# A change to a kernel

A Trainium2 kernel in raw Bass. Each change is traced through the code before it is run; then its result is given, and at the end why.

## The inputs

From the reference program:

~~~python
kernel_name = 'mk_early_fusion_embed_d1_tok_img1024_r4_1e73f5'
~~~

The reference program's inputs, by name, type and shape:

~~~text
x: float32 [8, 64, 256, 4]
x_txt: int32 [8, 128]
L0_tok_Wq_w: float32 [64, 64]
L0_tok_Wq_b: float32 [64]
L0_tok_Wk_w: float32 [64, 64]
L0_tok_Wk_b: float32 [64]
L0_tok_Wv_w: float32 [64, 64]
L0_tok_Wv_b: float32 [64]
L0_tok_w_bias: float32 [256, 256]
L0_tok_out_w: float32 [256, 256]
L0_tok_out_b: float32 [256]
L0_tok_ln_g: float32 [256]
L0_tok_ln_b: float32 [256]
L0_tok_local_mask: bool [256, 256]
L0_txt_emb: float32 [8000, 256]
L0_txt_Wq: float32 [4, 256, 256]
L0_txt_Wk: float32 [4, 256, 256]
L0_txt_Wv: float32 [4, 256, 256]
L0_txt_Wc: float32 [4, 256, 256]
L0_txt_W1: float32 [4, 256, 1024]
L0_txt_b1: float32 [4, 1024]
L0_txt_W2: float32 [4, 1024, 256]
L0_txt_b2: float32 [4, 256]
L0_txt_g1: float32 [4, 256]
L0_txt_be1: float32 [4, 256]
L0_txt_g2: float32 [4, 256]
L0_txt_be2: float32 [4, 256]
L0_attn_attention_mask: int32 [4, 1024]
L0_attn_Wq: float32 [256, 256]
L0_attn_bq: float32 [256]
L0_attn_Wqa: float32 [256, 256]
L0_attn_bqa: float32 [256]
L0_attn_Wk: float32 [256, 256]
L0_attn_bk: float32 [256]
L0_attn_Wka: float32 [256, 256]
L0_attn_bka: float32 [256]
L0_attn_Wv: float32 [256, 256]
L0_attn_bv: float32 [256]
L0_attn_gamma: float32 [256]
L0_attn_beta: float32 [256]
L0_ffn_w_g: float32 [256, 8]
L0_ffn_c_fc: float32 [8, 256, 1024]
L0_ffn_c_proj: float32 [8, 1024, 256]
~~~

## The kernel

This version passes the check below. Parts that the changes do not touch are left out, as marked.

~~~python
import concourse.bass as bass
from concourse import mybir
from contextlib import ExitStack
F32 = mybir.dt.float32
I32 = mybir.dt.int32
U32 = mybir.dt.uint32
U8 = mybir.dt.uint8
BF16 = mybir.dt.bfloat16
F32R = mybir.dt.float32r
ACT = mybir.ActivationFunctionType
ALU = mybir.AluOpType
AX = mybir.AxisListType
P = 128
B, F, L_TOK, HT = 8, 64, 256, 4
D = 256
DC = D // P
L_TXT = 128
VOCAB, H, KD, M, LAYERS = 8000, 16, 16, 1024, 4
MC = M // P
TPB = (L_TOK + L_TXT) // P
NT = B * TPB
E, TOPK = 8, 2
# ... lines 23 to 30 left out
START = 64
C_ID, C_TRI, C_STRI, C_ONE = 0, 128, 256, 384
C_EO, C_INV, C_IOTA, C_E960, C_NHALF = 512, 514, 517, 525, 533
C_TRASH = 534
C_PE = C_TRASH + TOPK * NT
C_ME, C_SC, C_EOQ = C_PE + D, C_PE + D + 2, C_PE + D + 4
C_BASE, C_SPARE, C_ROWID = C_EOQ + 2, C_EOQ + 2 + TOPK * E, C_EOQ + 2 + TOPK * E + 15
C_ALL = C_ROWID + NT
# ... lines 39 to 43 left out
    def link(self, ins):
        self.n += 1
        ins.then_inc(self.sem, 1)
        self.eng.wait_ge(self.sem, self.base + self.n)
    def end(self, per):
        assert self.n == per, self.n
def program(nc, a, out):
    with ExitStack() as ctx:
        def sb(name, shape, dt=F32):
            return ctx.enter_context(nc.sbuf_tensor(name, shape, dt))
# ... lines 54 to 59 left out
        K = sb("consts", [P, C_ALL])
        ident = K[:, C_ID:C_ID + P]
        tri = K[:, C_TRI:C_TRI + P]
        stri = K[:, C_STRI:C_STRI + P]
        ones = K[:, C_ONE:C_ONE + P]
        Hs = sb("hidden", [P, NT, D])
        ps = ctx.enter_context(nc.psum_tensor("banks", [P, 8, 512], F32))
        s = dict(nc=nc, a=a, out=out, sem=sem, K=K, ident=ident, tri=tri, stri=stri, ones=ones, Hs=Hs, ps=ps)
# ... lines 68 to 81 left out
        with blk:
            @blk.sync
            def _(sp):
                sp.dma_start(K[:], a["const"]).then_inc(k_ld, 16)
# ... lines 86 to 104 left out
        cut, at = {}, 0
# ... lines 106 to 117 left out
        s["txt_w"] = [dict(qkv=shared(txt_mem, f"w_qkv{p}", [P, DC, 3, D], F32), wc=shared(txt_mem, f"w_c{p}", [P, DC, D], F32), w1=shared(txt_mem, f"w_1{p}", [P, DC, M], F32),
                           w2=shared(txt_mem, f"w_2{p}", [P, MC, D], F32), vec=shared(txt_mem, f"w_vec{p}", [P, 5, D], F32), b1=shared(txt_mem, f"w_b1{p}", [P, MC], F32)) for p in range(2)]
        for f, made in built:
            if f is mid_phase:
                txt_mem.close()
                s["expert_w"] = dict(WS=shared(expert_mem, "w_raw", [P, 2, DC * M], F32),
                                     FC=[shared(expert_mem, f"w_fc_{x}0", [P, DC, M], F32R) for x in ("hi", "lo")],
                                     PJ=[shared(expert_mem, f"w_proj_{x}0", [P, MC, D], F32R) for x in ("hi", "lo")])
# ... lines 126 to 131 left out
def Hst(Hs, tile, c=None):
    x = Hs[:, bass.ds(tile, 1), :].rearrange("p o d -> p (o d)")
    return x if c is None else x[:, c * P:(c + 1) * P]
def load_text_layer(sp, s, lay, p):
# ... lines 136 to 138 left out
    for i, n in enumerate(("Wq", "Wk", "Wv")):
        sp.dma_start(w["qkv"][:, :, i, :], at(n)[bass.ds(lay, 1)].rearrange("o (c p) n -> p (o c) n", p=P)).then_inc(done, 16)
# ... lines 141 to 161 left out
def tok_phase(s, made):
# ... lines 163 to 169 left out
    nc, a, K, ident, Hs, ps, sb = s["nc"], s["a"], s["K"], s["ident"], s["Hs"], s["ps"], s["sb"]
# ... lines 171 to 193 left out
    with blk:
# ... lines 195 to 215 left out
        def _(pool):
# ... lines 217 to 219 left out
            for b in range(B):
                pool.indirect_dma_start(out=Hs[:, b * TPB + 2, :], out_offset=None, in_=a["L0_txt_emb"],
                                        in_offset=bass.IndirectOffsetOnAxis(ap=ids[:, b:b + 1], axis=0)).then_inc(txt["sw_emb"], 16)
            for t in range(B):
                pool.wait_ge(g["tvar_done"], START + t + 1)
                nc.gpsimd.tensor_tensor(out=RS[:, t % 2, :], in0=VE[:, t % 2, :], in1=K[:, C_NHALF:C_NHALF + 1].to_broadcast([P, 2]), op=ALU.pow).then_inc(g["trstd_done"], 1)
        @blk.tensor
        def _(pe):
# ... lines 228 to 242 left out
            def y_columns(t, tt):
                pe.wait_ge(g["y_done"], START + 2 * t + tt + 1)
                pe.wait_ge(g["yt_done"], START + 2 * t + tt)
                for c in range(DC):
                    last = nc.tensor.transpose(ps[:, 6, c * P:(c + 1) * P], Y[:, tt, c * P:(c + 1) * P], ident)
                last.then_inc(g["yt_tr"], 1)
            def out_project(t, tt):
                pe.wait_ge(g["yt_done"], START + 2 * t + tt + 1)
                pe.wait_ge(g["tz_scaled"], START + 2 * t + tt)
                for c in range(DC):
                    last = nc.tensor.matmul(ps[:, 7, 0:D], YT[:, tt, c, :], ow[:, c, :], start=(c == 0), stop=(c == DC - 1))
                last.then_inc(g["o_done"], 1)
            pe.wait_ge(s["consts_loaded"], 16)
            pe.wait_ge(g["tw_load"], START + 16 * 3)
            for i in range(3):
                last = nc.tensor.transpose(ps[0:F, 0, i * F:(i + 1) * F], wraw[:, i, :], ident[0:F, 0:F])
            last.then_inc(g["tw_tr"], 1)
            pe.wait_ge(g["tw_exp"], START + 1)
            for sc in range(2):
                for tc in range(2):
                    last = nc.tensor.transpose(ps[:, 4, sc * 256 + tc * P:sc * 256 + (tc + 1) * P], wb[:, tc, sc * P:(sc + 1) * P], ident)
# ... lines 264 to 270 left out
            for t in range(B):
# ... lines 272 to 276 left out
                out_project(t, 0)
                if t + 1 < B:
                    mix(t + 1, 0)
                out_project(t, 1)
# ... lines 281 to 283 left out
        def _(act):
            def exps(t, lt):
                u = t % 2
                if lt == 0:
                    act.wait_ge(g["mix_done"], START + 2 * t - 2)
                    act.wait_ge(g["tz_scaled"], START + 2 * t - 2)
                act.wait_ge(g["proj_done"], START + 2 * t + lt + 1)
                v = ps[:, 2 * lt:2 * lt + 2, :].rearrange("p b (h f) -> p (b h) f", f=256)
                nc.scalar.activation(EK[:, u, lt, D:2 * D].rearrange("p (h f) -> p h f", f=F), v[:, :, F:2 * F], ACT.Exp)
                nc.scalar.activation(EQ[:, u, lt, :].rearrange("p (h f) -> p h f", f=F), v[:, :, 0:F], ACT.Exp, scale=-1.0)
                nc.scalar.activation(XR[:, u, lt, :].rearrange("p (h f) -> p h f", f=F), v[:, :, 3 * F:4 * F], ACT.Copy).then_inc(g["tokact_done"], 1)
            def columns_out(t, tt):
                act.wait_ge(g["yt_tr"], START + 2 * t + tt + 1)
                act.wait_ge(g["o_done"], START + 2 * t + tt - 1)
                nc.scalar.activation(YT[:, tt, :, :].rearrange("p c n -> p (c n)"), ps[:, 6, 0:D], ACT.Copy).then_inc(g["yt_done"], 1)
# ... lines 299 to 302 left out
            for lt in range(2):
                exps(0, lt)
            for t in range(B):
                if t + 1 < B:
                    exps(t + 1, 0)
                    exps(t + 1, 1)
# ... lines 309 to 311 left out
        def _(dve):
# ... lines 313 to 336 left out
            def norm(t, tt):
# ... lines 338 to 342 left out
                ch.link(nc.vector.tensor_scalar(out=z, in0=z, scalar1=MV[:, u, tt, 0:1], scalar2=RS[:, u, tt:tt + 1], op0=ALU.subtract, op1=ALU.mult))
                ch.link(nc.vector.tensor_tensor(out=z, in0=z, in1=gb[:, 0, :], op=ALU.mult))
                nc.vector.tensor_tensor(out=Hst(Hs, t * TPB + tt), in0=z, in1=gb[:, 1, :], op=ALU.add).then_inc(g["tok_out"], 1)
# ... lines 346 to 351 left out
            nc.vector.tensor_copy(WT[0:F, :, 3 * F:], ident[0:F, None, 0:F].to_broadcast([F, HT, F])).then_inc(g["tw_ready"], 1)
# ... lines 353 to 359 left out
            ic.link(nc.vector.tensor_scalar(out=idn[:], in0=idf[:], scalar1=0.0, scalar2=float(VOCAB), op0=ALU.is_lt, op1=ALU.mult))
            ic.link(nc.vector.tensor_tensor(out=idf[:], in0=idf[:], in1=idn[:], op=ALU.add))
            ic.link(nc.vector.tensor_scalar(out=idf[:], in0=idf[:], scalar1=0.0, scalar2=float(VOCAB - 1), op0=ALU.max, op1=ALU.min))
# ... lines 363 to 373 left out
                norm(t - 1, 1)
                residual(t, 1)
            norm(B - 1, 0)
            norm(B - 1, 1)
def txt_phase(s, made):
# ... lines 379 to 385 stand in the diff
        return {n: sem(n) for n in names}
    g = made
    nc, a, K, ident, Hs, ps, sb = s["nc"], s["a"], s["K"], s["ident"], s["Hs"], s["ps"], s["sb"]
    G = 4
    NS = 8
    STEPS = 2 * LAYERS
    W = s["txt_w"]
    identB = sb("ident_bf", [P, P], BF16)
    SEL = sb("shift_rows", [P, DC, P], BF16)
    hT = sb("hT", [P, DC, G * P])
    QT = sb("qT", [P, DC, G * P])
    Q2 = sb("qT_masked", [P, DC, G, 2, P])
    KT = sb("kT", [P, DC, G * P])
    K2 = sb("kT_masked", [P, DC, G, 2, P])
# ... lines 400 to 406 stand in the diff
    T2 = sb("heads_norm", [P, 16, KD])
    OT = sb("heads_outT", [P, DC, P])
    Z = sb("z1", [P, G, D])
    H1B = sb("h1_b2", [P, 2, G, D])
    h1T = sb("h1T", [P, DC, G * P])
    F1T = sb("ff1T", [P, MC, G * P])
    ST = sb("txt_st", [P, 2, G, 6])
    MV = sb("txt_mv", [P, 2, G, 2])
# ... lines 415 to 421 stand in the diff
        return W[(t // 2) % 2]
    def weights_in(eng, t):
        if t % 2 == 0:
            lay = t // 2
            eng.wait_ge(g[f"w_loaded{lay % 2}"], START + 192 * (lay // 2) + 192)
    blk = nc.Block()
    with blk:
# ... lines 429 to 435 left out
        def _(pool):
            pool.memset(NMP[:], 0.0).then_inc(g["ones_set"], 1)
            pool.memset(VA[:, :, :, :, KD:], 1.0).then_inc(g["ones_set"], 1)
            def rstd1(t, j):
                pool.wait_ge(g["var1_done"], START + G * t + j + 1)
                nc.gpsimd.tensor_tensor(out=RS[:, 0, j:j + 1], in0=VE[:, 0, j:j + 1], in1=K[:, C_NHALF:C_NHALF + 1], op=ALU.pow).then_inc(g["rstd1_done"], 1)
            def add_b2(t, j):
# ... lines 443 to 445 left out
                nc.gpsimd.tensor_tensor(out=H1B[:, t % 2, j, :], in0=Z[:, j, :], in1=w_of(t)["vec"][:, 0, :], op=ALU.add).then_inc(g["h1b_done"], 1)
            def rstd2(t, j):
# ... lines 448 to 450 left out
                nc.gpsimd.tensor_tensor(out=RS[:, 1, j:j + 1], in0=VE[:, 1, j:j + 1], in1=K[:, C_NHALF:C_NHALF + 1], op=ALU.pow).then_inc(g["rstd2_done"], 1)
            for t in range(STEPS):
# ... lines 453 to 464 left out
                add_b2(t, 3)
            for j in range(G):
                rstd2(STEPS - 1, j)
        @blk.tensor
        def _(pe):
# ... lines 470 to 480 stand in the diff
                    weights_in(pe, t)
                pe.wait_ge(g["ht_done"], START + G * t + j + 1)
                pe.wait_ge(g["v_done"], START + G * t + j - 1)
# ... lines 484 to 535 stand in the diff
                pe.wait_ge(g["heads_done"], START + G * t + j + 1)
                pe.wait_ge(g["h1t_done"], START + G * t + j)
                for c in range(DC):
                    last = nc.tensor.matmul(ps[:, BE, 0:D], OT[:, c, :], w_of(t)["wc"][:, c, :], start=(c == 0), stop=(c == DC - 1))
                last.then_inc(g["wc_mm"], 1)
            def h1_columns(t, j):
                pe.wait_ge(g["h1_done"], START + G * t + j + 1)
                for c in range(DC):
                    last = nc.tensor.transpose(ps[:, BE, D + c * P:D + (c + 1) * P], Z[:, j, c * P:(c + 1) * P], ident)
                last.then_inc(g["h1_tr"], 1)
# ... lines 546 to 551 stand in the diff
                    pe.wait_ge(g["ff1_done"], START + MC * t + m - 1)
                for c in range(DC):
                    last = nc.tensor.matmul(ps[:, BD[m % 2], :], w_of(t)["w1"][:, c, m * P:(m + 1) * P], h1T[:, c, :], start=(c == 0), stop=(c == DC - 1))
                last.then_inc(g["ff1_mm"], 1)
            def down(t, j, part):
                if t < 0:
                    return
                if part == 0:
                    pe.wait_ge(g["ff1_done"], START + MC * t + MC)
                    if j >= 2:
                        pe.wait_ge(g["z2_done"], START + G * t + j - 1)
                for m in range(4 * part, 4 * part + 4):
                    last = nc.tensor.matmul(ps[:, BD[j % 2], 0:D], F1T[:, m, j * P:(j + 1) * P], w_of(t)["w2"][:, m, :], start=(m == 0), stop=(m == MC - 1))
                if part == 1:
                    last.then_inc(g["ff2_mm"], 1)
            pe.wait_ge(g["emb_ready"], START + 1)
            pe.wait_ge(g["aids_ready"], START + 1 + DC)
            pe.wait_ge(g["ones_set"], START + 2)
            for j in range(G):
# ... lines 571 to 653 stand in the diff
                down(STEPS - 1, j, 0)
                down(STEPS - 1, j, 1)
        @blk.scalar
# ... lines 657 to 678 stand in the diff
                for x in range(2):
                    act.wait_ge(g["st_mm"], START + 2 * n + x + 1)
                    nc.scalar.activation(PR[:, n % 2, x, :], ps[:, BB + x, :], ACT.Exp).then_inc(g["exp_done"], 1)
            def h1_out(t, j):
                act.wait_ge(g["h1_tr"], START + G * t + j + 1)
                nc.scalar.activation(h1T[:, :, j * P:(j + 1) * P], ps[:, BE, D:2 * D].rearrange("p (c l) -> p c l", c=DC), ACT.Copy).then_inc(g["h1t_done"], 1)
            def relu(t, m):
                if t < 0:
                    return
                act.wait_ge(g["ff1_mm"], START + MC * t + m + 1)
                nc.scalar.activation(F1T[:, m, :], ps[:, BD[m % 2], :], ACT.Relu, bias=w_of(t)["b1"][:, m:m + 1]).then_inc(g["ff1_done"], 1)
            for j in range(G):
                h_out(0, j)
            for j in range(G):
# ... lines 693 to 698 stand in the diff
                    weights_in(act, u)
                relu(u, 0)
                shift_out(t, 0)
                relu(u, 1)
                exps(t, 0)
# ... lines 704 to 706 left out
                exps(t, 1)
                relu(u, 4)
                shift_out(t, 2)
                relu(u, 5)
                exps(t, 2)
                relu(u, 6)
# ... lines 713 to 744 stand in the diff
        def _(dve):
            nc.vector.tensor_copy(identB[:], ident).then_inc(g["aids_ready"], 1)
            for c in range(DC):
                nc.vector.tensor_copy(SEL[:, c, :], K[:, C_SC + c:C_SC + c + 1].to_broadcast([P, P])).then_inc(g["aids_ready"], 1)
            dve.wait_ge(g["ones_set"], START + 2)
            dve.wait_ge(g["sw_emb"], 16 * B)
            hv = Hs[:].rearrange("p (b t) d -> p b t d", t=TPB)[:, :, TPB - 1, :]
            nc.vector.tensor_tensor(out=hv, in0=hv, in1=K[:, None, C_PE:C_PE + D].to_broadcast([P, B, D]), op=ALU.add).then_inc(g["emb_ready"], 1)
            ch = Chain(dve, g["txt_chain"])
# ... lines 754 to 772 stand in the diff
                dve.wait_ge(g["heads_read"], START + G * t + j + 1)
                ch.link(nc.vector.reciprocal(RC[:], T1[:, :, KD]))
                ch.link(nc.vector.tensor_tensor(out=T2[:], in0=T1[:, :, 0:KD], in1=RC[:, :, None].to_broadcast([P, 16, KD]), op=ALU.mult))
                dve.wait_ge(g["wc_mm"], START + G * t + j)
                nc.vector.transpose(OT[:].rearrange("p c l -> p (c l)"), T2[:].rearrange("p a k -> p (a k)")).then_inc(g["heads_done"], 1)
# ... lines 778 to 782 left out
            def norm(z, i, j, ga, be, to, count):
                ch.link(nc.vector.tensor_scalar(out=z, in0=z, scalar1=MV[:, i, j, 0:1], scalar2=RS[:, i, j:j + 1], op0=ALU.subtract, op1=ALU.mult))
                ch.link(nc.vector.tensor_tensor(out=z, in0=z, in1=ga, op=ALU.mult))
                nc.vector.tensor_tensor(out=to, in0=z, in1=be, op=ALU.add).then_inc(g[count], 1)
            def residual1(t, j):
# ... lines 788 to 790 left out
                nc.vector.tensor_tensor(out=Z[:, j, :], in0=ps[:, BE, 0:D], in1=Hst(Hs, tile_of(t, j)), op=ALU.add).then_inc(g["z1_done"], 1)
                dve.wait_ge(g["z1_done"], START + G * t + j + 1)
                stats(Z[:, j, :], 0, j, t, "var1_done")
            def norm1(t, j):
                dve.wait_ge(g["rstd1_done"], START + G * t + j + 1)
                norm(Z[:, j, :], 0, j, w_of(t)["vec"][:, 1, :], w_of(t)["vec"][:, 2, :], Z[:, j, :], "h1_done")
            def residual2(t, j):
                if t < 0:
                    return
                dve.wait_ge(g["ff2_mm"], START + G * t + j + 1)
                dve.wait_ge(g["h1b_done"], START + G * t + j + 1)
                z = H1B[:, t % 2, j, :]
                nc.vector.tensor_tensor(out=z, in0=ps[:, BD[j % 2], 0:D], in1=z, op=ALU.add).then_inc(g["z2_done"], 1)
                dve.wait_ge(g["z2_done"], START + G * t + j + 1)
                stats(z, 1, j, t, "var2_done")
            def norm2(t, j):
                if t < 0:
# ... lines 808 to 853 stand in the diff
                    norm2(STEPS - 1, j - 1)
            norm2(STEPS - 1, G - 1)
GROUPS = ((0, 1), (2, 3), (4, 5), (6,), (7,))
ROW = D + 4
C_TOK, C_IDX, C_W0, C_W1 = D, D + 1, D + 2, D + 3
def mid_phase(s, made):
# ... lines 860 to 869 left out
    nc, a, K, ident, Hs, ps, sb = s["nc"], s["a"], s["K"], s["ident"], s["Hs"], s["ps"], s["sb"]
# ... lines 871 to 875 left out
    SCALE = float(D) ** -0.5
# ... lines 877 to 906 left out
    NM = sb("a_negmax", [P, 2, TPB])
# ... lines 908 to 927 left out
    KEPT = sb("kept", [P, NG, TOPK])
    SL = sb("slots", [P, NG, TOPK])
# ... lines 930 to 948 left out
    with blk:
        @blk.sync
        def _(sp):
# ... lines 952 to 957 left out
            for n in range(NT):
                sp.wait_ge(g["attn_out"], START + n + 1)
                sp.dma_start(s["acc"][n * P:(n + 1) * P, :], Hs[:, n, :]).then_inc(g["acc_filled"], 16)
            sp.wait_ge(g["acc_filled"], START + 16 * (NT + 1))
        @blk.gpsimd
        def _(pool):
            def rstd1(b):
                pool.wait_ge(g["avar_done"], START + b + 1)
                nc.gpsimd.tensor_tensor(out=RS[:, b % 2, :], in0=VE[:, b % 2, :], in1=K[:, C_NHALF:C_NHALF + 1].to_broadcast([P, TPB]), op=ALU.pow).then_inc(g["arstd_done"], 1)
            def rstd3(b):
                pool.wait_ge(g["var3_done"], START + b + 1)
                nc.gpsimd.tensor_tensor(out=RS3[:], in0=VE3[:], in1=K[:, C_NHALF:C_NHALF + 1].to_broadcast([P, TPB]), op=ALU.pow).then_inc(g["rstd3_done"], 1)
# ... lines 970 to 998 left out
        def _(pe):
            pe.wait_ge(g["aw_load"], START + 16 * 13)
            for mc in range(DC):
                for c in range(DC):
                    last = nc.tensor.transpose(ps[:, 0, mc * D + c * P:mc * D + (c + 1) * P], W[:, c, 0, mc * P:(mc + 1) * P], ident)
# ... lines 1004 to 1016 left out
            def u_columns(n):
# ... lines 1018 to 1025 left out
                for c in range(DC):
                    last = nc.tensor.transpose(ps[:, u_bank(n), c * P:(c + 1) * P], U[:, (n // TPB) % 2, n % TPB, c * P:(c + 1) * P], ident)
                last.then_inc(g["u_tr"], 1)
            def project(n):
# ... lines 1030 to 1032 left out
                for i, bank, count in ((0, B_QA[n % 2], "qa_mm"), (1, B_KV, "kv_mm")):
                    if i == 1:
                        pe.wait_ge(g["keys_done"], START + n)
                    nc.tensor.matmul(ps[:, bank, :], onesB[0:3, :], ROWS[:, i * 2 * D:(i + 1) * 2 * D], start=True, stop=False)
                    for c in range(DC):
                        last = nc.tensor.matmul(ps[:, bank, :], GT[:, j, c, :], W[:, c, 2 * i:2 * i + 2, :].rearrange("p i n -> p (i n)"), start=False, stop=(c == DC - 1))
                    last.then_inc(g[count], 1)
            def running_sum(n, use, src):
                b, j = n // TPB, n % TPB
                bank = sum_bank(n, use)
                for i in range(j):
                    nc.tensor.matmul(ps[:, bank, 0:D], ones, src[:, i, :], start=(i == 0), stop=False)
                return nc.tensor.matmul(ps[:, bank, 0:D], tri, src[:, j, :], start=(j == 0), stop=True)
# ... lines 1046 to 1060 left out
            def mixed_columns(n):
# ... lines 1062 to 1069 left out
                for c in range(DC):
                    last = nc.tensor.transpose(ps[:, m_bank(n), c * P:(c + 1) * P], Mx[:, n % TPB, c * P:(c + 1) * P], ident)
                last.then_inc(g["m_tr"], 1)
            def key_logits(n):
                j, bank = n % TPB, sum_bank(n, 1)
# ... lines 1075 to 1079 left out
                nc.tensor.matmul(ps[:, bank, 0:D], onesB[0:3, :], ROWS[:, 4 * D:5 * D], start=True, stop=False)
                for c in range(DC):
                    last = nc.tensor.matmul(ps[:, bank, 0:D], MT[:, j, c, :], WKA[:, c, :], start=False, stop=(c == DC - 1))
                last.then_inc(g["klog_mm"], 1)
            def x_columns(n):
# ... lines 1085 to 1092 left out
                for c in range(DC):
                    last = nc.tensor.transpose(ps[:, x_bank(n), c * P:(c + 1) * P], X3[:, n, c * P:(c + 1) * P], ident)
# ... lines 1095 to 1148 left out
        def _(act):
            act.wait_ge(g["wqT_tr"], START + 1)
            nc.scalar.activation(WQT[:].rearrange("p c n -> p (c n)"), ps[:, 0, :], ACT.Copy).then_inc(g["wqT_done"], 1)
            def normed(b):
                u = b % 2
                act.wait_ge(g["shift1_done"], START + b + 1)
                for j in range(TPB):
                    if b >= 2:
                        act.wait_ge(g["u_tr"], START + TPB * (b - 2) + j + 1)
                    nc.scalar.activation(U[:, u, j, :], Hst(Hs, TPB * b + j), ACT.Identity, scale=RS[:, u, j:j + 1], bias=SH[:, u, j:j + 1]).then_inc(g["u_done"], 1)
            def columns_out(n):
                act.wait_ge(g["u_tr"], START + n + 1)
                act.wait_ge(g["kv_mm"], START + n - 2)
                for c in range(DC):
                    last = nc.scalar.activation(GT[:, n % TPB, c, :], ps[:, u_bank(n), c * P:(c + 1) * P], ACT.Identity, scale=COL[:, 0, c:c + 1], bias=COL[:, 1, c:c + 1])
                last.then_inc(g["gt_done"], 1)
            def exp1(n):
# ... lines 1166 to 1168 left out
                nc.scalar.activation(E1[:, j, :], ps[:, B_QA[n % 2], D:2 * D], ACT.Exp, bias=NM[:, 0, j:j + 1], accum_out=SM[:, 0, j:j + 1]).then_inc(g["exp1_done"], 1)
            def kv_out(n):
# ... lines 1171 to 1174 left out
                nc.scalar.activation(KV[:, b % 2, j, :], ps[:, B_KV, :], ACT.Copy, scale=K[:, C_INV + j:C_INV + j + 1]).then_inc(g["keys_done"], 1)
            def mixed_out(n):
                act.wait_ge(g["m_tr"], START + n + 1)
                act.wait_ge(g["klog_mm"], START + n - 2)
                nc.scalar.activation(MT[:, n % TPB, :, :].rearrange("p c n -> p (c n)"), ps[:, m_bank(n), 0:D], ACT.Copy).then_inc(g["mt_done"], 1)
            def exp2(n):
# ... lines 1181 to 1183 left out
                nc.scalar.activation(E2[:, j, :], ps[:, sum_bank(n, 1), 0:D], ACT.Exp, bias=NM[:, 1, j:j + 1], accum_out=SM[:, 1, j:j + 1]).then_inc(g["exp2_done"], 1)
            def x_rows(b):
                act.wait_ge(g["shift3_done"], START + b + 1)
                for j in range(TPB):
                    n = TPB * b + j
                    nc.scalar.activation(X3[:, n, 0:D], Hst(Hs, n), ACT.Identity, scale=RS3[:, j:j + 1], bias=SH3[:, j:j + 1]).then_inc(g["x_done"], 1)
            def x_columns_out(n):
# ... lines 1191 to 1193 left out
                nc.scalar.activation(XT[:, n % TPB, :, :].rearrange("p c n -> p (c n)"), ps[:, x_bank(n), 0:D], ACT.Copy).then_inc(g["rt_done"], 1)
# ... lines 1195 to 1198 left out
            def weight_hi(i):
                x, cols = i // 4, slice((i % 4) * 512, (i % 4) * 512 + 512)
                act.wait_ge(xp[f"ew_loaded{x}"], START + 16)
                nc.scalar.activation(first_w[x][0][:, cols], WS[:, x, cols], ACT.Copy).then_inc(g[("fc0_hi", "pj0_hi")[x]], 1)
# ... lines 1203 to 1242 left out
        def _(dve):
# ... lines 1244 to 1247 left out
            def stats1(b):
# ... lines 1249 to 1251 left out
                for j in range(TPB):
                    last = nc.vector.bn_stats(ST[:, u, j, :], Hst(Hs, TPB * b + j))
# ... lines 1254 to 1263 left out
            def row_max1(n):
# ... lines 1265 to 1267 left out
                nc.vector.tensor_reduce(out=NM[:, 0, j:j + 1], in_=ps[:, B_QA[n % 2], D:2 * D], op=ALU.max, axis=AX.X, negate=True).then_inc(g["max1_done"], 1)
# ... lines 1269 to 1280 left out
            def row_max2(n):
                j = n % TPB
                dve.wait_ge(g["klog_mm"], START + n + 1)
                nc.vector.tensor_reduce(out=NM[:, 1, j:j + 1], in_=ps[:, sum_bank(n, 1), 0:D], op=ALU.max, axis=AX.X, negate=True).then_inc(g["max2_done"], 1)
# ... lines 1285 to 1293 left out
            def add_rows(n):
                dve.wait_ge(g["tm_done"], START + n + 1)
                nc.vector.tensor_tensor(out=Hst(Hs, n), in0=TM[:, n % TPB, :], in1=Hst(Hs, n), op=ALU.add).then_inc(g["attn_out"], 1)
            def stats3(b):
                for j in range(TPB):
                    dve.wait_ge(g["attn_out"], START + TPB * b + j + 1)
                    last = nc.vector.bn_stats(ST3[:, j, :], Hst(Hs, TPB * b + j))
# ... lines 1301 to 1311 left out
            def picks(i):
# ... lines 1313 to 1329 left out
                nc.vector.tensor_tensor(out=GAP[:, 0:nt], in0=TP[:, 1, 0:nt], in1=TP[:, 0, 0:nt], op=ALU.subtract).then_inc(g["gap_done"], 1)
# ... lines 1331 to 1344 left out
            def slots(i):
# ... lines 1346 to 1349 left out
                kept, sl = KEPT[:, 0:nt, :], SL[:, 0:nt, :]
# ... lines 1351 to 1365 left out
                nc.vector.tensor_tensor(out=SI[:, t0:t0 + nt, :], in0=sl, in1=kept, op=ALU.subtract).then_inc(g["slots_done"], 1)
# ... lines 1367 to 1394 left out
            nc.vector.scalar_tensor_tensor(out=ROWS[:], in0=BP[:, 2, :], scalar=ident[0:3, 2:3], in1=ROWS[:], op0=ALU.mult, op1=ALU.add).then_inc(g["bias_rows"], 1)
            shift1(1)
            dve.wait_ge(g["zeros_set"], START + 1)
            nc.vector.tensor_copy(Z0[:, :, C_TOK].bitcast(I32), K[:, C_SPARE:C_SPARE + 15]).then_inc(g["zeros_set"], 1)
# ... lines 1399 to 1443 left out
def expert_phase(s, made):
# ... lines 1445 to 1450 left out
    nc, a, K, ident, Hs, ps, sb = s["nc"], s["a"], s["K"], s["ident"], s["Hs"], s["ps"], s["sb"]
    TH = CTN // 2
    WS = s["expert_w"]["WS"]
    FC = [s["expert_w"]["FC"], [sb(f"w_fc_{x}1", [P, DC, M], F32R) for x in ("hi", "lo")]]
    PJ = [s["expert_w"]["PJ"], [sb(f"w_proj_{x}1", [P, MC, D], F32R) for x in ("hi", "lo")]]
# ... lines 1456 to 1465 left out
    STEPS = 2 * E
    PIECES = 4
    PW = DC * M // PIECES
    def piece(n, i):
        if n % 2 == 1 and (n + 1) // 2 < E:
            x, to, which = (n + 1) // 2, FC, 0
        elif n % 2 == 0 and n >= 2:
            x, to, which = n // 2, PJ, 1
# ... lines 1474 to 1479 left out
    with blk:
# ... lines 1481 to 1519 left out
        def _(pe):
# ... lines 1521 to 1542 left out
            def down(n):
                h, e = n % 2, n // 2
                if e == 0:
                    pe.wait_ge(g["w_split1"], START + 1)
                else:
                    pe.wait_ge(g["pj_lo"], START + PIECES * e)
                pe.wait_ge(g["g_split"], START + n * MC + MC)
                for t in range(TH):
                    pe.wait_ge(g["ye_done"], START + n * TH + (t - 1))
                    for m in range(MC):
                        for x, y in PAIRS:
                            last = nc.tensor.matmul(ps[0:CT, 5 + t % 2, 0:D], GH[x][:, h, m, t * CT:(t + 1) * CT], PJ[e % 2][y][:, m, :],
                                                    start=((m, x, y) == (0, 0, 0)), stop=((m, x) == (MC - 1, 1)))
                    last.then_inc(g["down_mm"], 1)
# ... lines 1557 to 1566 left out
        def _(act):
            def weight_hi(n, i):
# ... lines 1569 to 1578 left out
                nc.scalar.activation(hi, raw, ACT.Copy).then_inc(g[("fc_hi", "pj_hi")[which]], 1)
            for n in range(STEPS):
                h = n % 2
                act.wait_ge(g["down_mm"], START + n * TH - TH)
                for m in range(MC):
# ... lines 1584 to 1587 left out
                    nc.scalar.activation(GH[0][:, h, m, :], G4[:, m % 4, :], ACT.Copy).then_inc(g["g_hi"], 1)
# ... lines 1589 to 1596 left out
        def _(dve):
# ... lines 1598 to 1613 left out
            def columns_out(n):
# ... lines 1615 to 1619 left out
                for c in range(DC):
                    dve.wait_ge(g["xt_hi"], START + 2 * n + (c + 1))
                    nc.vector.tensor_tensor(out=XT[1][:, h, c, :], in0=ps[:, c, 0:HALF], in1=XT[0][:, h, c, :].bitcast(F32), op=ALU.subtract).then_inc(g["xt_done"], 1)
            def weight_lo(n, i):
# ... lines 1624 to 1628 left out
                nc.vector.tensor_tensor(out=lo, in0=raw, in1=hi.bitcast(F32), op=ALU.subtract).then_inc(g[("fc_lo", "pj_lo")[which]], 1)
            def split_gelu(n):
                dve.wait_ge(g["down_mm"], START + n * TH - TH)
                for m in range(MC):
                    dve.wait_ge(g["g_hi"], START + n * MC + m + 1)
                    nc.vector.tensor_tensor(out=GH[1][:, n % 2, m, :], in0=G4[:, m % 4, :], in1=GH[0][:, n % 2, m, :].bitcast(F32), op=ALU.subtract).then_inc(g["g_split"], 1)
# ... lines 1635 to 1698 left out
~~~

## The check

Each version is built for the chip and then run in the instruction-level simulator with its race detector on. The run must end, and the outputs must be finite and agree with the reference within bounds. A version can fail by a data race, a semaphore race, a deadlock, NaN or inf, wrong values, a read of memory that it has not written, or a refusal by the build. The simulator fills memory that was never written with NaN and refuses most reads of bytes that still belong to an earlier tile.

## Change 1, to the kernel above

~~~diff
--- before.py
+++ after.py
@@ -379,7 +379,7 @@
     sem = s["sem"]
     if made is None:
         names = ["ids_loaded", "ids_chain", "ids_ready", "sw_emb", "emb_ready", "w_loaded0", "w_loaded1", "aids_ready", "ones_set",
-                 "h_tr", "ht_done", "qk_mm", "q_done", "k_done", "v_mm", "v_done", "s_mm", "shift_done", "shift_tr", "shiftT_done",
+                 "h_tr", "ht_done", "qk_mm", "q_done", "q2_done", "k_done", "k2_done", "v_mm", "v_done", "s_mm", "shift_done", "shift_tr", "shiftT_done",
                  "st_mm", "exp_done", "pv_mm", "heads_read", "heads_done", "wc_mm", "z1_done", "var1_done", "rstd1_done", "h1_done", "h1b_done",
                  "h1_tr", "h1t_done", "ff1_mm", "ff1_done", "ff2_mm", "z2_done", "var2_done", "rstd2_done", "txt_out",
                  "txt_chain", "txt_waited"]
@@ -400,7 +400,7 @@
     VA = sb("v_ones", [P, 2, G, H, 2 * KD])
     NM = sb("neg_max", [P, 8])
     NMP = sb("shift_parts", [P, G, 32], BF16)
-    NMT = sb("shiftT", [P, 2, P], BF16)
+    NMT = sb("shiftT", [P, 2, 2, P], BF16)
     PR = sb("probsT", [P, 2, 2, 512])
     T1 = sb("heads_raw", [P, 16, 32])
     RC = sb("recip", [P, 16])
@@ -415,7 +415,7 @@
     VE = sb("txt_ve", [P, 2, G])
     RS = sb("txt_rs", [P, 2, G])
     BA, BB, BC, BE, BD = 0, 2, 4, 5, (6, 7)
-    BV = (BD[0], BA + 1)
+    BV = (BA, BA + 1)
     def tile_of(t, j):
         return (t % 2) * (G * TPB) + j * TPB + 2
     def w_of(t):
@@ -470,11 +470,11 @@
             def h_columns(t, j):
                 if t >= 2:
                     pe.wait_ge(g["txt_out"], START + G * (t - 2) + j + 1)
-                    if j == 0:
-                        pe.wait_ge(g["z2_done"], START + G * (t - 2) + G)
-                pe.wait_ge(g["ht_done"], START + G * t + j)
+                    if j < 2:
+                        pe.wait_ge(g["z2_done"], START + G * (t - 2) + 3 + j)
+                pe.wait_ge(g["ht_done"], START + G * t + j - 1)
                 for c in range(DC):
-                    last = nc.tensor.transpose(ps[:, BD[1], c * P:(c + 1) * P], Hst(Hs, tile_of(t, j), c), ident)
+                    last = nc.tensor.transpose(ps[:, BD[j % 2], c * P:(c + 1) * P], Hst(Hs, tile_of(t, j), c), ident)
                 last.then_inc(g["h_tr"], 1)
             def v_rows(t, j):
                 if j == 0:
@@ -484,52 +484,78 @@
                 for c in range(DC):
                     last = nc.tensor.matmul(ps[:, BV[j % 2], 0:D], hT[:, c, j * P:(j + 1) * P], w_of(t)["qkv"][:, c, 2, :], start=(c == 0), stop=(c == DC - 1))
                 last.then_inc(g["v_mm"], 1)
-            def qk_columns(t, dc):
-                pe.wait_ge(g["v_done"], START + G * t + G)
-                pe.wait_ge(g["ht_done"], START + G * t + G)
-                for i, bank in ((1, BA + dc), (0, BD[dc])):
-                    for c in range(DC):
-                        last = nc.tensor.matmul(ps[:, bank, :], w_of(t)["qkv"][:, c, i, dc * P:(dc + 1) * P], hT[:, c, :], start=(c == 0), stop=(c == DC - 1))
-                    last.then_inc(g["qk_mm"], 1)
-            def scores(t, sl):
-                j, p = sl // 2, sl % 2
-                if sl == 0:
-                    pe.wait_ge(g["q_done"], START + 2 * t + 2)
-                    pe.wait_ge(g["k_done"], START + 2 * t + 2)
+            def k_columns(t, dc):
+                if dc == 0:
+                    pe.wait_ge(g["v_done"], START + G * t + G)
+                    pe.wait_ge(g["ht_done"], START + G * t + G)
+                    if t > 0:
+                        pe.wait_ge(g["exp_done"], START + 2 * NS * t)
                 for c in range(DC):
-                    for x in range(2):
-                        r = 32 * (2 * p + x)
-                        last = nc.tensor.matmul(ps[:, BA + x, c * 256:(c + 1) * 256], QT[r:r + 32, c, j * P:(j + 1) * P],
-                                                K2[r:r + 32, c, j, :, :].rearrange("p e l -> p (e l)"), start=True, stop=True)
+                    last = nc.tensor.matmul(ps[:, BB + dc, :], w_of(t)["qkv"][:, c, 1, dc * P:(dc + 1) * P], hT[:, c, :], start=(c == 0), stop=(c == DC - 1))
+                last.then_inc(g["qk_mm"], 1)
+            def q_columns(t, dc):
+                for c in range(DC):
+                    last = nc.tensor.matmul(ps[:, BD[dc], :], w_of(t)["qkv"][:, c, 0, dc * P:(dc + 1) * P], hT[:, c, :], start=(c == 0), stop=(c == DC - 1))
+                last.then_inc(g["qk_mm"], 1)
+            def score(t, sl, i):
+                j, c, r = sl // 2, sl % 2, 32 * i
+                return nc.tensor.matmul(ps[:, BA + i % 2, (i // 2) * 256:(i // 2 + 1) * 256], QT[r:r + 32, c, j * P:(j + 1) * P],
+                                        K2[r:r + 32, c, j, :, :].rearrange("p e l -> p (e l)"), start=True, stop=True)
+            def scores_upper(t, sl):
+                if sl < 2:
+                    pe.wait_ge(g["q_done"], START + 2 * t + sl + 1)
+                    pe.wait_ge(g["k2_done"], START + 2 * t + sl + 1)
+                for i in (2, 3):
+                    score(t, sl, i)
+            def scores_lower(t, sl):
+                for i in (0, 1):
+                    last = score(t, sl, i)
                 last.then_inc(g["s_mm"], 1)
+            def score_by_key(t, sl, i):
+                j, c, r = sl // 2, sl % 2, 32 * i
+                nc.tensor.matmul(ps[:, BB + i % 2, (i // 2) * 256:(i // 2 + 1) * 256], KT[r:r + 32, c, j * P:(j + 1) * P],
+                                 Q2[r:r + 32, c, j, :, :].rearrange("p e l -> p (e l)"), start=True, stop=False)
+            def shift(t, sl, i):
+                c, r = sl % 2, 32 * i
+                return nc.tensor.matmul(ps[:, BB + i % 2, (i // 2) * 256:(i // 2 + 1) * 256], SEL[r:r + 32, c, :],
+                                        NMT[r:r + 32, sl % 2, :, :].rearrange("p e l -> p (e l)"), start=False, stop=True)
             def shift_columns(t, sl):
                 pe.wait_ge(g["shift_done"], START + NS * t + sl + 1)
                 nc.tensor.transpose(ps[:, BA, 0:P // 2].bitcast(BF16), NMP[:].rearrange("p b r -> p (b r)"), identB[:]).then_inc(g["shift_tr"], 1)
-            def scores_by_key(t, sl):
-                j, p, n = sl // 2, sl % 2, NS * t + sl
+            def slot(t, sl):
+                n = NS * t + sl
                 pe.wait_ge(g["shiftT_done"], START + n + 1)
-                for c in range(DC):
-                    for x in range(2):
-                        r = 32 * (2 * p + x)
-                        nc.tensor.matmul(ps[:, BB + x, c * 256:(c + 1) * 256], KT[r:r + 32, c, j * P:(j + 1) * P],
-                                         Q2[r:r + 32, c, j, :, :].rearrange("p e l -> p (e l)"), start=True, stop=False)
-                    for x in range(2):
-                        r = 32 * (2 * p + x)
-                        last = nc.tensor.matmul(ps[:, BB + x, c * 256:(c + 1) * 256], SEL[r:r + 32, c, :],
-                                                NMT[r:r + 32, :, :].rearrange("p e l -> p (e l)"), start=False, stop=True)
-                        if c == DC - 1:
-                            last.then_inc(g["st_mm"], 1)
+                if sl < 2:
+                    pe.wait_ge(g["q2_done"], START + 2 * t + sl + 1)
+                if sl == 0:
+                    pe.wait_ge(g["k2_done"], START + 2 * t + 2)
+                    pe.wait_ge(g["k_done"], START + 2 * t + 2)
+                else:
+                    pe.wait_ge(g["exp_done"], START + 2 * n)
+                for i in (0, 1):
+                    score_by_key(t, sl, i)
+                if sl + 1 < NS:
+                    scores_upper(t, sl + 1)
+                for i in (0, 1):
+                    shift(t, sl, i)
+                if sl > 0:
+                    values(t, sl - 1)
+                if sl + 1 < NS:
+                    scores_lower(t, sl + 1)
+                for i in (2, 3):
+                    score_by_key(t, sl, i)
+                for i in (2, 3):
+                    shift(t, sl, i).then_inc(g["st_mm"], 1)
             def values(t, sl):
-                j, p, n = sl // 2, sl % 2, NS * t + sl
+                j, c, n = sl // 2, sl % 2, NS * t + sl
                 pe.wait_ge(g["heads_read"], START + G * t + j)
                 pe.wait_ge(g["v_done"], START + G * t + j + 1)
                 pe.wait_ge(g["exp_done"], START + 2 * n + 2)
-                for b in range(4):
-                    for x in range(2):
-                        i = 2 * p + x
-                        c, e = b // 2, b % 2
+                for e in range(2):
+                    for i in range(4):
+                        b = 2 * (i // 2) + e
                         to = ps[32 * i:32 * i + 32, BC, c * 256:(c + 1) * 256].rearrange("p (q e l) -> p q e l", e=2, l=32)[:, :, e, :]
-                        last = nc.tensor.matmul(to, VA[:, t % 2, j, c * 8 + 2 * i + e, :], PR[:, n % 2, x, b * P:(b + 1) * P].rearrange("p (q l) -> p q l", l=32),
+                        last = nc.tensor.matmul(to, VA[:, t % 2, j, c * 8 + 2 * i + e, :], PR[:, n % 2, i % 2, b * P:(b + 1) * P].rearrange("p (q l) -> p q l", l=32),
                                                 start=True, stop=True, tile_position=(0, 32 * i))
                 last.then_inc(g["pv_mm"], 1)
             def out_project(t, j):
@@ -546,6 +572,8 @@
             def up(t, m):
                 if t < 0:
                     return
+                if m < 2:
+                    pe.wait_ge(g["q2_done"], START + 2 * (t + 1) + m + 1 if t + 1 < STEPS else START + 2 * STEPS)
                 if m == 0:
                     pe.wait_ge(g["h1t_done"], START + G * t + G)
                 if m >= 2:
@@ -571,83 +599,75 @@
                 h_columns(0, j)
             for j in range(G):
                 v_rows(0, j)
-            for dc in range(DC):
-                qk_columns(0, dc)
-            scores(0, 0)
+            k_columns(0, 0)
+            q_columns(0, 0)
+            k_columns(0, 1)
+            scores_upper(0, 0)
+            q_columns(0, 1)
+            scores_lower(0, 0)
             for t in range(STEPS):
                 u = t - 1
                 up(u, 0)
                 shift_columns(t, 0)
                 up(u, 1)
-                scores_by_key(t, 0)
-                scores(t, 1)
+                slot(t, 0)
                 up(u, 2)
-                values(t, 0)
                 shift_columns(t, 1)
                 up(u, 3)
-                scores_by_key(t, 1)
-                scores(t, 2)
+                slot(t, 1)
                 up(u, 4)
-                values(t, 1)
                 shift_columns(t, 2)
                 up(u, 5)
-                scores_by_key(t, 2)
-                scores(t, 3)
-                out_project(t, 0)
+                slot(t, 2)
                 up(u, 6)
-                values(t, 2)
                 shift_columns(t, 3)
                 up(u, 7)
-                scores_by_key(t, 3)
-                scores(t, 4)
+                slot(t, 3)
+                out_project(t, 0)
                 down(u, 0, 0)
-                values(t, 3)
-                h1_columns(t, 0)
                 shift_columns(t, 4)
                 down(u, 0, 1)
-                scores_by_key(t, 4)
-                scores(t, 5)
+                slot(t, 4)
+                down(u, 1, 0)
+                shift_columns(t, 5)
+                h1_columns(t, 0)
+                down(u, 1, 1)
+                slot(t, 5)
                 out_project(t, 1)
-                down(u, 1, 0)
-                values(t, 4)
-                shift_columns(t, 5)
-                down(u, 1, 1)
-                scores_by_key(t, 5)
-                scores(t, 6)
                 down(u, 2, 0)
-                values(t, 5)
-                h1_columns(t, 1)
                 shift_columns(t, 6)
                 down(u, 2, 1)
-                scores_by_key(t, 6)
-                scores(t, 7)
-                out_project(t, 2)
+                slot(t, 6)
                 down(u, 3, 0)
                 down(u, 3, 1)
-                values(t, 6)
                 more = t + 1 < STEPS
                 shift_columns(t, 7)
+                h1_columns(t, 1)
+                slot(t, 7)
                 if more:
                     h_columns(t + 1, 0)
-                scores_by_key(t, 7)
-                if more:
                     h_columns(t + 1, 1)
                     v_rows(t + 1, 0)
+                out_project(t, 2)
+                if more:
                     h_columns(t + 1, 2)
                     v_rows(t + 1, 1)
                 values(t, 7)
-                h1_columns(t, 2)
                 if more:
                     h_columns(t + 1, 3)
                     v_rows(t + 1, 2)
                     v_rows(t + 1, 3)
+                h1_columns(t, 2)
+                if more:
+                    k_columns(t + 1, 0)
                 out_project(t, 3)
                 if more:
-                    qk_columns(t + 1, 0)
-                    qk_columns(t + 1, 1)
+                    q_columns(t + 1, 0)
+                    k_columns(t + 1, 1)
+                    scores_upper(t + 1, 0)
+                    q_columns(t + 1, 1)
+                    scores_lower(t + 1, 0)
                 h1_columns(t, 3)
-                if more:
-                    scores(t + 1, 0)
             for m in range(MC):
                 up(STEPS - 1, m)
             for j in range(G):
@@ -657,22 +677,21 @@
         def _(act):
             def h_out(t, j):
                 act.wait_ge(g["h_tr"], START + G * t + j + 1)
-                nc.scalar.activation(hT[:, :, j * P:(j + 1) * P], ps[:, BD[1], 0:D].rearrange("p (c l) -> p c l", c=DC), ACT.Copy).then_inc(g["ht_done"], 1)
+                nc.scalar.activation(hT[:, :, j * P:(j + 1) * P], ps[:, BD[j % 2], 0:D].rearrange("p (c l) -> p c l", c=DC), ACT.Copy).then_inc(g["ht_done"], 1)
             def v_out(t, j):
                 act.wait_ge(g["v_mm"], START + G * t + j + 1)
                 nc.scalar.activation(VA[:, t % 2, j, :, 0:KD], ps[:, BV[j % 2], 0:D].rearrange("p (h k) -> p h k", k=KD), ACT.Copy).then_inc(g["v_done"], 1)
             def q_out(t, dc):
                 act.wait_ge(g["qk_mm"], START + 4 * t + 2 * dc + 2)
-                nc.scalar.activation(QT[:, dc, :], ps[:, BD[dc], :], ACT.Copy, scale=float(KD) ** -0.5)
+                nc.scalar.activation(QT[:, dc, :], ps[:, BD[dc], :], ACT.Copy, scale=float(KD) ** -0.5).then_inc(g["q_done"], 1)
+            def q_masked(t, dc):
                 for e in range(2):
                     last = nc.scalar.activation(Q2[:, dc, :, e, :], ps[:, BD[dc], :].rearrange("p (g l) -> p g l", g=G), ACT.Copy, scale=K[:, C_EOQ + e:C_EOQ + e + 1])
-                last.then_inc(g["q_done"], 1)
+                last.then_inc(g["q2_done"], 1)
             def shift_out(t, sl):
-                p = sl % 2
                 act.wait_ge(g["shift_tr"], START + NS * t + sl + 1)
                 for e in range(2):
-                    last = nc.scalar.activation(NMT[64 * p:64 * p + 64, e, :], ps[64 * p:64 * p + 64, BA, 0:P // 2].bitcast(BF16), ACT.Copy,
-                                                scale=K[64 * p:64 * p + 64, C_ME + e:C_ME + e + 1])
+                    last = nc.scalar.activation(NMT[:, sl % 2, e, :], ps[:, BA, 0:P // 2].bitcast(BF16), ACT.Copy, scale=K[:, C_ME + e:C_ME + e + 1])
                 last.then_inc(g["shiftT_done"], 1)
             def exps(t, sl):
                 n = NS * t + sl
@@ -693,6 +712,8 @@
                 v_out(0, j)
             for dc in range(DC):
                 q_out(0, dc)
+            for dc in range(DC):
+                q_masked(0, dc)
             for t in range(STEPS):
                 u = t - 1
                 if u >= 0:
@@ -713,32 +734,34 @@
                 shift_out(t, 3)
                 relu(u, 7)
                 exps(t, 3)
-                h1_out(t, 0)
                 shift_out(t, 4)
                 exps(t, 4)
                 shift_out(t, 5)
+                h1_out(t, 0)
                 exps(t, 5)
-                h1_out(t, 1)
                 shift_out(t, 6)
                 exps(t, 6)
                 more = t + 1 < STEPS
                 shift_out(t, 7)
+                h1_out(t, 1)
+                exps(t, 7)
                 if more:
                     h_out(t + 1, 0)
-                exps(t, 7)
-                if more:
                     h_out(t + 1, 1)
                     v_out(t + 1, 0)
                     h_out(t + 1, 2)
                     v_out(t + 1, 1)
-                h1_out(t, 2)
-                if more:
                     h_out(t + 1, 3)
                     v_out(t + 1, 2)
                     v_out(t + 1, 3)
-                    for dc in range(DC):
-                        q_out(t + 1, dc)
+                h1_out(t, 2)
+                if more:
+                    q_out(t + 1, 0)
+                    q_masked(t + 1, 0)
+                    q_out(t + 1, 1)
                 h1_out(t, 3)
+                if more:
+                    q_masked(t + 1, 1)
             for m in range(MC):
                 relu(STEPS - 1, m)
         @blk.vector
@@ -754,19 +777,20 @@
             ch.begin(0)
             def k_out(t, dc):
                 dve.wait_ge(g["qk_mm"], START + 4 * t + 2 * dc + 1)
-                kt = ps[:, BA + dc, :].rearrange("p (g l) -> p g l", g=G)
-                nc.vector.tensor_copy(KT[:, dc, :], ps[:, BA + dc, :])
+                kt = ps[:, BB + dc, :].rearrange("p (g l) -> p g l", g=G)
                 for e in range(2):
                     last = nc.vector.tensor_scalar(out=K2[:, dc, :, e, :], in0=kt, scalar1=K[:, C_EO + e:C_EO + e + 1], scalar2=None, op0=ALU.mult)
-                last.then_inc(g["k_done"], 1)
+                last.then_inc(g["k2_done"], 1)
+            def k_plain(t, dc):
+                nc.vector.tensor_copy(KT[:, dc, :], ps[:, BB + dc, :]).then_inc(g["k_done"], 1)
             def row_max(t, sl):
-                p = sl % 2
+                c = sl % 2
                 dve.wait_ge(g["s_mm"], START + NS * t + sl + 1)
                 ch.link(nc.vector.tensor_reduce(out=NM[:], in_=ps[:, BA:BA + 2, :].rearrange("p b (i l) -> p (b i) l", i=4), op=ALU.max, axis=AX.X, negate=True))
-                parts = NMP[:, 2 * p:2 * p + 2, 0:8].rearrange("p b (i x) -> p b i x", x=2)
-                nm = NM[:].rearrange("p (b i) -> p b i", b=2)
-                ch.link(nc.vector.tensor_copy(parts[:, :, :, 0], nm))
-                nc.vector.tensor_tensor(out=parts[:, :, :, 1], in0=nm, in1=parts[:, :, :, 0], op=ALU.subtract).then_inc(g["shift_done"], 1)
+                parts = NMP[:, :, 4 * c:4 * c + 4].rearrange("p (h b) (e x) -> p b h e x", b=2, x=2)
+                nm = NM[:].rearrange("p (b h e) -> p b h e", b=2, h=2)
+                ch.link(nc.vector.tensor_copy(parts[:, :, :, :, 0], nm))
+                nc.vector.tensor_tensor(out=parts[:, :, :, :, 1], in0=nm, in1=parts[:, :, :, :, 0], op=ALU.subtract).then_inc(g["shift_done"], 1)
             def heads_out(t, j):
                 dve.wait_ge(g["pv_mm"], START + NS * t + 2 * j + 2)
                 nc.vector.transpose(T1[:].rearrange("p a l -> p (a l)"), ps[:, BC, :]).then_inc(g["heads_read"], 1)
@@ -808,46 +832,50 @@
                     return
                 dve.wait_ge(g["rstd2_done"], START + G * t + j + 1)
                 norm(H1B[:, t % 2, j, :], 1, j, w_of(t)["vec"][:, 3, :], w_of(t)["vec"][:, 4, :], Hst(Hs, tile_of(t, j)), "txt_out")
-            for dc in range(DC):
-                k_out(0, dc)
+            k_out(0, 0)
+            k_plain(0, 0)
             row_max(0, 0)
+            k_out(0, 1)
+            k_plain(0, 1)
             for t in range(STEPS):
                 u = t - 1
                 weights_in(dve, t)
                 row_max(t, 1)
                 row_max(t, 2)
+                row_max(t, 3)
                 heads_out(t, 0)
-                row_max(t, 3)
+                row_max(t, 4)
                 residual1(t, 0)
                 norm1(t, 0)
-                row_max(t, 4)
+                row_max(t, 5)
                 heads_out(t, 1)
                 residual2(u, 0)
-                row_max(t, 5)
+                row_max(t, 6)
                 residual1(t, 1)
+                residual2(u, 1)
                 norm1(t, 1)
                 norm2(u, 0)
-                residual2(u, 1)
-                row_max(t, 6)
+                row_max(t, 7)
+                residual2(u, 2)
+                residual2(u, 3)
                 heads_out(t, 2)
-                residual2(u, 2)
                 norm2(u, 1)
-                row_max(t, 7)
                 residual1(t, 2)
-                residual2(u, 3)
+                norm2(u, 2)
                 norm1(t, 2)
-                norm2(u, 2)
                 norm2(u, 3)
                 heads_out(t, 3)
                 more = t + 1 < STEPS
+                if more:
+                    k_out(t + 1, 0)
                 residual1(t, 3)
                 if more:
-                    k_out(t + 1, 0)
+                    k_plain(t + 1, 0)
                 norm1(t, 3)
                 if more:
+                    row_max(t + 1, 0)
                     k_out(t + 1, 1)
-                if more:
-                    row_max(t + 1, 0)
+                    k_plain(t + 1, 1)
             for j in range(G):
                 residual2(STEPS - 1, j)
                 if j:
~~~

### Trace

1. The diff, hunk by hunk.
- Semaphores `q2_done` and `k2_done` are added.
- `NMT` grows from [P,2,P] to [P,2,2,P] BF16, 512 bytes more per partition.
- `BV` moves from banks (6,1) to (0,1).
- `h_columns` alternates banks 6 and 7, with waits `z2_done` at `3 + j` and `ht_done` at `j - 1`.
- Scores, keyed scores, shift and values now take `c = sl % 2` with four row groups i. K columns move to banks 2 and 3.
- `up` gains a `q2_done` wait.
- The PE, ACT and DVE schedules are reordered.
- ACT splits `q_out` and `q_masked`. `shift_out` covers all partitions.
- DVE splits `k_out` and `k_plain`. `row_max` gets new `NMP` indexing.

2. Layout of the shifts. Score i goes to bank `BA + i % 2`, columns `(i // 2) * 256`, holding (e, l). `NM` is therefore (b, h, e) with i = 2h + b. `parts` takes group (h b), columns `4c + 2e + x`. The old layout wrote `0:8` as ((c,e), x), the same column numbers, so `SEL[:, c]` and the `C_ME` masks select the same rows. Could stale columns of the other c leak in? They are finite (`NMP` is memset first, `ones_set` waited), and the selection by c that the old code also relied on removes them. The operands have three free dims, within the three-dim patterns of a tensor_tensor.

3. Values. `b = 2*(i//2)+e` and `PR[..., i % 2, b*P]` name columns `(i//2)*256 + e*128` of bank i % 2, which is where `score_by_key` wrote them. Head `c*8+2*i+e` and output columns `c*256` are as before.

4. PSUM bits in banks 2 and 3. The order is key 0, key 1, shift 0, shift 1, then key 2, key 3, shift 2, shift 3. Key 2 starts in bank 2 and clears its bits; is group 0 still open? Shift 0 has already been issued, and the Trainium skill's TensorE page says matmuls start and complete in program order. Group 0 is closed.

5. Row tiles in one bank. The Trainium skill's PSUM page warns that two row tiles writing one bank × quadrant at once collide. Bank 2 gets shift 0 (rows 0) and later key 2 (rows 64). Between them stand `scores_lower` 0 and 1 on row tiles 0 and 1, which must follow shifts 0 and 1 on those tiles, so key 2 starts after them. In bank 0, upper 2 starts about when key 0 does; lower 0 follows key 0 and a whole shift 0 on row tile 0. With `values` present, full-row matmuls also intervene. In the opening, `q_columns(0, 1)` separates upper from lower. This spacing is deliberate, though no semaphore guards slot 0.

6. Banks 0 and 1. `v_rows(t+1, 0)` writes bank 0 after `slot(t, 7)`, which waited for `shiftT_done` n+1, hence for `row_max` and `shift_out`. `k_columns` waits for all `v_done` before the scores reuse them. `row_max(sl+1)` waits for `s_mm`, issued after `shiftT_done` was met. No overlap appears.

7. Banks 2 and 3. `k_columns(t, 0)` waits `exp_done` at 2*NS*t, for t=1 all 16 exps. The qk counts are k0=1, q0=2, k1=3, q1=4; `k_out` waits `2*dc + 1`, `q_out` `2*dc + 2`. Slot 0 waits `k2_done` and `k_done` at 2t+2, so both K banks are read out before key 0 overwrites. Later slots wait `exp_done` at 2n. `st_mm` rises twice per slot, at shift 2 (bank 2 complete) and shift 3.

8. Banks 6 and 7. `h_columns(t+1, 0)` waits z2 count 3 of step t-1, the last reader of bank 6; j=1 waits 4 for bank 7. At t+1=1 there are no downs, and the readers are `q_out` and `q_masked`; slots 0 and 1 waited for `q2_done` 1 and 2. For j=2, `ht_done` at G*t+1 covers `h_out` 0. `up(u, 0)` and `up(u, 1)` wait q2 counts 2t+1 and 2t+2, and the tail waits 2*STEPS=16, the total reached.

9. SBUF reuse. `NMT[:, sl % 2]` is rewritten after `shift_tr` of sl, which PE issues after the shifts of sl-2. `PR[:, n % 2]` is written after st_mm of n, behind values n-2 on PE. `K2` and `QT` writes for c=1 while c=0 is read touch different bytes; the next step's writes wait on `qk_mm`, behind slot 7's reads.

10. Deadlock, middle trip. `slot(t, 3)` holds values 2, which needs `heads_read` G*t+1; DVE runs `heads_out(t, 0)` after `row_max(t, 3)`, whose s_mm comes from slot 2. Slot 5 needs `heads_out(t, 1)`, placed after `row_max(t, 5)`, and values 3 ran in slot 4. Slot 7 needs `heads_out(t, 2)`, after `row_max(t, 7)` and residual2 2 and 3; downs 2 and 3 were issued before. `h1_columns(t, 0)` stands before slot 5, and `norm1(t, 0)` before `row_max(t, 5)`; ACT's `h1_out(t, 0)` precedes exps 5. `h1_columns(t, 1)` matches `h1_out` before exps 7.

11. Deadlock, step end. `h_columns(t+1, 1)` needs `norm2(u, 1)`, before `residual1(t, 2)`. `out_project(t, 2)` precedes h column 2, which needs `norm2(u, 2)` after that residual. `out_project(t, 3)` needs `heads_out(t, 3)`, before `k_out(t+1, 0)`. `row_max(t+1, 0)` precedes `k_out(t+1, 1)`, and lower 0 needs only c=0. `h1_out(t, 3)` precedes `q_masked(t+1, 1)`, and `h1_columns(t, 3)` waits on neither `q2_done` nor `k_out(1)`.

12. Does moving `norm2(u, 2)` ahead of `norm1(t, 2)` deadlock with Pool? It needs `rstd2(u, 2)` queued before any `add_b2(t, 2)` that waits on `norm1(t, 2)`. Pool's loop order is left out. The old DVE order produced var2 of (u,2) before var1 of (t,2), so the early order is natural, but it stays unproved.

13. Weighing. No certain fault is found. The riskiest new access is `score_by_key` 2 into bank 2 after shift 0 of another row tile, closed by `scores_lower` 0 and 1 between them. Residual doubts are the unseen Pool order (a hang) and an over-strict row-tile check (a race). The forecast is a pass.

Verdict before the run: it passes the check (chance of passing: 75 in 100).

### Result

The version failed with a data race.

~~~text
PsumBankConflict: PSUM bank conflict (core 0): PE WRITE(banks) and the earlier PE WRITE(banks) both use PSUM bank 0, partitions 0-31, and nothing orders them: the earlier instruction is PE instruction #190 and engine PE is only synchronized with PE instructions through #187. PSUM collision: two Tensor Engine matmuls from different row tiles (stationary operands at SBUF partitions 64 and 0, tiling mode 32x128) write the same PSUM bank quadrant (partitions 0-127 and 0-127) without ordering. The PE array runs different row tiles of one tiling mode concurrently; on trn2 this is NRT error 1004 (PSUM_COLLISION) at 4 or more fp32 columns per matmul and silently wrong sums at 1-2 columns.
Prior Instruction I-1492 :  PE Matmult wait:S[k2_done]>=65 out=[dt.float32@banks_set+256:[[4096, 128], [1, 256]]] in=[dt.float32@kT_masked_set+131072:[[2048, 32], [1, 256]], dt.float32@qT_set+65536:[[1024, 32], [1, 128]]] start_tensor_calc=True stop_tensor_calc=True tile_size=(32, 128) tile_position=(64, 0) 
Current Instruction I-1496 :  PE Matmult out=[dt.float32@banks_set:[[4096, 128], [1, 256]]] in=[dt.float32@kT_masked_set:[[2048, 32], [1, 256]], dt.float32@qT_set:[[1024, 32], [1, 128]]] start_tensor_calc=True stop_tensor_calc=True tile_size=(32, 128) tile_position=(0, 0) 
~~~

## Trying a fix

The earlier write, I-1492 (#190, waiting for `k2_done` 65), is score 2 of `scores_upper(0, 0)`: row 64, bank 0, columns 256 on. The current write, I-1496, is score 0 of `scores_lower(0, 0)`: row 0, same bank. The change's `BA + i % 2` puts two row tiles in each bank, and only `q_columns(0, 1)` separates them here. Its matmuls supply no completion wait; PE's own waits reach #187, the end of `q_columns(0, 0)`. Every later upper/lower pair has the same slip, and so do `shift` 0, 1 and `score_by_key` 2, 3 in banks 2 and 3. PE must wait for the first pair's completion. Four 256-column scores need both banks, so waits are right; counting extra steps on `s_mm` and `st_mm` needs no new semaphore.

~~~diff
--- before.py
+++ after.py
@@ -507,6 +507,8 @@
                     pe.wait_ge(g["k2_done"], START + 2 * t + sl + 1)
                 for i in (2, 3):
-                    score(t, sl, i)
+                    last = score(t, sl, i)
+                last.then_inc(g["s_mm"], 1)
             def scores_lower(t, sl):
+                pe.wait_ge(g["s_mm"], START + 2 * (NS * t + sl) + 1)
                 for i in (0, 1):
                     last = score(t, sl, i)
@@ -538,9 +540,11 @@
                     scores_upper(t, sl + 1)
                 for i in (0, 1):
-                    shift(t, sl, i)
+                    last = shift(t, sl, i)
+                last.then_inc(g["st_mm"], 1)
                 if sl > 0:
                     values(t, sl - 1)
                 if sl + 1 < NS:
                     scores_lower(t, sl + 1)
+                pe.wait_ge(g["st_mm"], START + 3 * n + 1)
                 for i in (2, 3):
                     score_by_key(t, sl, i)
@@ -697,5 +701,5 @@
                 n = NS * t + sl
                 for x in range(2):
-                    act.wait_ge(g["st_mm"], START + 2 * n + x + 1)
+                    act.wait_ge(g["st_mm"], START + 3 * n + x + 2)
                     nc.scalar.activation(PR[:, n % 2, x, :], ps[:, BB + x, :], ACT.Exp).then_inc(g["exp_done"], 1)
             def h1_out(t, j):
@@ -786,5 +790,5 @@
             def row_max(t, sl):
                 c = sl % 2
-                dve.wait_ge(g["s_mm"], START + NS * t + sl + 1)
+                dve.wait_ge(g["s_mm"], START + 2 * (NS * t + sl) + 2)
                 ch.link(nc.vector.tensor_reduce(out=NM[:], in_=ps[:, BA:BA + 2, :].rearrange("p b (i l) -> p (b i) l", i=4), op=ALU.max, axis=AX.X, negate=True))
                 parts = NMP[:, :, 4 * c:4 * c + 4].rearrange("p (h b) (e x) -> p b h e x", b=2, x=2)
~~~

Each second row-tile pair now waits for the first pair's last matmul, which covers both banks. `s_mm` rises twice per slot and `st_mm` three times; `row_max` and `exps` wait at the new totals. The next slot's first increment follows `shiftT_done` or `exp_done`, so no semaphore race should appear. PE waits only for its own earlier work. The risks are a left-out reader of either count and a hidden hang through the unseen Pool order; a pass is likely. Chance of passing: 85 in 100.

The patched version passed the check.

The run confirms that the new waits end the reported race and that the renumbered `s_mm` and `st_mm` counts neither race nor hang. It was not run on a chip, and neither wait was tested without the other. The patch cures the fault by enforcing completion. It rules out any overlap of upper with lower scores, and of shifts 0 and 1 with keys 2 and 3. The printed code shows no further place to mend.

## Why change 1 failed

The rule is the Trainium skill's PSUM page: TensorE writes from different row tiles of one tiling mode into one bank and quadrant must be synchronized by software, disjoint columns included. Before the change each bank had a single row tile within a slot, and the waits for `shiftT_done` and `exp_done` stood between slots.

Whether the chip collides at this pair is unclear, because the full-row matmuls of `q_columns(0, 1)` stand between.

The trace in hindsight. Step 5 reached the exact place and hazard, then closed it: "In the opening, `q_columns(0, 1)` separates upper from lower. This spacing is deliberate, though no semaphore guards slot 0." It took intervening work for synchronization, although the printed `scores_lower` contains no wait.

The same step closes shift 0 against `score_by_key` 2 with `scores_lower` 0 and 1. Starting after them in program order is not waiting for completion, and in `slot(t, 7)` the guard `if sl + 1 < NS` removes them altogether. Step 13 repeats that closure and calls the check possibly "over-strict". Step 6 ends with "No overlap appears" for banks 0 and 1, but it does not test upper against lower scores there, which is the reported pair.

The contrast was in the diff: the removed `scores` and `scores_by_key` paired `r = 32 * (2 * p + x)` with banks `BA + x` and `BB + x`. Step 5 also passes upper 2 against lower 0 inside `slot` on the strength of key 0, shift 0 and `values`, again with no wait on upper 2. The patched version covers all three places of step 5: the wait in `scores_lower` serves the opening and `slot`, and the wait on `st_mm` stands before key 2.

To carry over. When a change puts more than one row tile of one tiling mode into a PSUM bank quadrant, look for a wait or an explicit drain that covers the earlier tile's completion before the other tile writes; disjoint columns and intervening matmuls do not satisfy the check.
